# A change to a kernel

A Trainium2 kernel in raw Bass. Each change is traced through the code before it is run; then its result is given, and at the end why.

## The inputs

From the reference program:

~~~python
kernel_name = 'mk_prb_d1_jaxref_r8_616b84'
~~~

The reference program's inputs, by name, type and shape:

~~~text
L0_attn_x: float32 [4, 512, 128]
L0_attn_w_qkv: float32 [384, 128]
L0_attn_w_proj: float32 [128, 128]
L0_attn_b_proj: float32 [128]
L0_attn_rel_bias_table: float32 [32, 16]
L0_ffn_q_nw: float32 [255, 128]
L0_ffn_q_nb: float32 [255]
L0_ffn_q_w1: float32 [256, 128, 16]
L0_ffn_q_b1: float32 [256, 16]
L0_ffn_q_w2: float32 [256, 16, 128]
L0_ffn_q_b2: float32 [256, 128]
L0_ffn_k_nw: float32 [255, 128]
L0_ffn_k_nb: float32 [255]
L0_ffn_k_w1: float32 [256, 128, 16]
L0_ffn_k_b1: float32 [256, 16]
L0_ffn_k_w2: float32 [256, 16, 128]
L0_ffn_k_b2: float32 [256, 128]
L0_ffn_v_nw: float32 [255, 128]
L0_ffn_v_nb: float32 [255]
L0_ffn_v_w1: float32 [256, 128, 16]
L0_ffn_v_b1: float32 [256, 16]
L0_ffn_v_w2: float32 [256, 16, 128]
L0_ffn_v_b2: float32 [256, 128]
L0_ffn_f_nw: float32 [255, 128]
L0_ffn_f_nb: float32 [255]
L0_ffn_f_w1: float32 [256, 128, 16]
L0_ffn_f_b1: float32 [256, 16]
L0_ffn_f_w2: float32 [256, 16, 128]
L0_ffn_f_b2: float32 [256, 128]
~~~

## The kernel

This version passes the check below. Parts that the changes do not touch are left out, as marked.

~~~python
from contextlib import ExitStack
import concourse.bass as bass
from concourse import mybir
F32 = mybir.dt.float32
F32R = mybir.dt.float32r
BF16 = mybir.dt.bfloat16
I32 = mybir.dt.int32
ALU = mybir.AluOpType
ACT = mybir.ActivationFunctionType
X = mybir.AxisListType.X
P = 128
NB, NS = 4, 512
KT = NS // P
NT = NB * KT
H, D = 16, 8
HG = 4
HR = P // HG
NG = H // HG
BUCKETS = 32
SAT = 96
WIN = P + 2 * SAT
STRIP = 2 * NS - P
LEAVES, LW, NODES = 256, 16, 256
LB = P // LW
BLK = LEAVES // LB
TILES = NT + BLK
GT = 4
LOGIT_BANKS = (2, 3, 4, 5, 6, 7, 0, 1)
GROUPS = TILES // GT
GPS = GROUPS // NG
NTREE = 3
TF = 3
ROW = P + 1
WROW = 2 * P + 1
U = HG * KT
LAG = 4
SLOTS = U + LAG
WEIGH_AT = 5
STAGES = [(1, "x0"), (3, "h0"), (5, "m0"), (6, "x1"), (8, "y0"), (9, "h1"), (11, "m1"), (13, "x2"), (15, "y1"),
          (17, "h2"), (18, "m2"), (19, "y2")]
EPS_LN, EPS_SD = 1e-5, 1e-5
LOWEST = -3.0e38
C_ID, C_LQ, C_LK, C_HEAD, C_ONE, C_LEAF, C_B8, C_T, C_REV, C_N = 0, 128, 129, 130, 134, 138, 139, 171, 219, 347
CREDIT = {"ks": 1, "km": 1, "max": 2, "acc": 1, "osb": 1, "pv": 8, "p2": 17, "ot": 1, "pr": 1, "at": 1, "ex": 2,
          "yl": 1, "hr": 1, "hh": 1, "hm": 1, "mk": 1, "yy": 1, "st": 16,
          "f_xs": 2, "f_h": 2, "f_hr": 2, "f_hm": 2, "f_y": 2, "f_yl": 2, "f_st0": 16, "f_st1": 16}
FG = 4
F_PE = "x0 x1 h0 m0 x2 h1 m1 x3 y0 h2 m2 y1 h3 m3 y2 y3".split()
F_DVE = "x0 x1 x2 m0 x3 m1 y0 m2 y1 m3 y2 y3".split()
def window(kt):
    return max(0, P * kt - SAT), min(NS, P * kt + P + SAT)
def stages(tree, g, at):
    return [] if tree is None else [(what[0], GPS * g + int(what[1])) for slot_, what in STAGES if slot_ == at]
def backward(a):
    (step, n), (one, cols) = a.ap
    return bass.AP(tensor=a.tensor, offset=a.offset + one * (cols - 1), ap=[[step, n], [-one, cols]])
def build(nc, x, wq, wk, wv, wp, bp, table, onehot, cf, cb, nw, nb, wl, b2, out):
    bias_hi = nc.dram_tensor("bias_hi", [H, 2 * NS], F32).ap()
    bias_lo = nc.dram_tensor("bias_lo", [H, 2 * NS], F32).ap()
    bias_bf = nc.dram_tensor("bias_bf", [H, 2 * NS], BF16).ap()
    xs = [nc.dram_tensor(f"xs{t}", [TILES * P, ROW], F32).ap() for t in range(2)]
    ys = [nc.dram_tensor(f"ys{t}", [TILES * P, P], F32).ap() for t in range(NTREE)]
    ctx = ExitStack()
    with ctx:
        def sb(name, shape, dt=F32):
            return ctx.enter_context(nc.sbuf_tensor(name, shape, dt))
        xnT = sb("xnT", [P, NB * NS])
        u_hi = sb("u_hi", [P, H, WIN], F32R)
        u_lo = sb("u_lo", [P, H, WIN], F32R)
        strip = sb("strip", [P, H, STRIP], BF16)
        qs = sb("qs", [P, 2, NS], F32R)
        km = sb("km", [P, 2, HG, NS], F32R)
        ks = sb("ks", [P, NS])
        pt = sb("pt", [P, 2, HG, NS])
        osb = sb("osb", [P, NS])
        v_all = sb("v_all", [P, NT, P])
        v_aug = sb("v_aug", [P, 2, KT, HG, HR])
        mx = sb("mx", [P, KT, P])
        att = sb("att", [P, KT, P])
        attT = sb("attT", [P, NS])
        acc = sb("acc", [P, NT, P])
        wq_s = sb("wq_s", [P, NG, P])
        wk_s = sb("wk_s", [P, NG, P])
        wv_s = sb("wv_s", [P, P])
        wp_s = sb("wp_s", [P, P])
        rc = sb("rc", [P, KT, HG])
        far = sb("far", [P, 2, H])
        cst = sb("cst", [P, C_N])
        rev_r = sb("rev_r", [P, P], F32R)
        cbt = sb("cbt", [P, 2, P], BF16)
        xr = sb("xr", [P, NT, ROW])
        yt = sb("yt", [P, NTREE, NT, P])
        xl = sb("xl", [P, 2, GT, ROW])
        wt = sb("wt", [P, 2, GT, WROW])
        xTs = sb("xTs", [P, GT, P])
        hr = sb("hr", [P, GT, P])
        hm = sb("hm", [P, GT, P])
        yl = sb("yl", [P, GT, P])
# ... lines 99 to 101 left out
        st = sb("st", [P, 8, NT])
        whole = sb("whole", [P, NT + BLK], I32)
        sm = sb("sm", [P, 5, TILES])
        flat = lambda a: a.rearrange("p a b -> p (a b)")
        t1, t2, t3 = flat(pt[:, 0]), flat(pt[:, 1]), flat(yt[:, 0])
        xn2T = flat(yt[:, 1])
        end = strip[:].rearrange("p a b -> p (a b)").bitcast(F32)
        tok = lambda a: a.rearrange("p (t c) -> p t c", c=P)
        f_hi = km[0:H, 0, 0:2].rearrange("p a b -> p (a b)")
        f_lo = km[0:H, 0, 2:4].rearrange("p a b -> p (a b)")
        f_bf = attT[0:H, :].bitcast(BF16)
        bpb = att[:, 0, :]
        tab_s = osb[0:BUCKETS, 0:H]
        b_ex, b_pT = (ks[:], flat(mx[:])), (osb[:], attT[:])
        f_wt = end[:, 0:FG * GT * WROW].rearrange("p (q t c) -> p q t c", q=FG, c=WROW)
        f_xl = end[:, FG * GT * WROW:FG * GT * (WROW + ROW)].rearrange("p (q t c) -> p q t c", q=FG, c=ROW)
        f_xTs, f_hr, f_hm, f_yl = (tuple(pt[:, k // 2, k % 2 * 2 + i].rearrange("p (t c) -> p t c", c=P)
                                         for i in range(2)) for k in range(4))
        ps = ctx.enter_context(nc.psum_tensor("ps", [P, 8, NS], F32))
        OB, WB = 4, 6
        BB = {"x": 5, "h": 5, "m": 7, "y": 7}
        PJ = (1, 0)
        bank = lambda i: ps[:, i, :]
        S = {n: ctx.enter_context(nc.semaphore(n)) for n in (
            "d_x d_c d_w d_u d_b d_f d_z d_n d_sc z_mx "
            "sl tick rt_in rt_out ones ln_sub ln_sq ln_out xT_ps xT_sb tab_ps tab_sb v_ps v_sb lg bit oh5 rk rt id wsc "
# ... lines 128 to 131 left out
        LD = [S["ld0"], S["ld1"]]
        FX, FW = ([S[f"{n}{q}"] for q in range(FG)] for n in ("fx", "fw"))
        FST = [S["f_st0"], S["f_st1"]]
        block = ctx.enter_context(nc.Block())
        def f_weights(eng, m, q, tiles):
            for k in tiles:
                e = eng.value_load(ew[0:1, bass.ds(m * GT + (TF * TILES + k), 1)], min_val=0, max_val=4 * BLK - 1)
                eng.dma_start(f_wt[:, q, k, :], wl[bass.ds(e, 1), :, :].rearrange("a p c -> p (a c)")).then_inc(FW[q], 16)
        @block.sync
        def _(sp):
            for n, k in CREDIT.items():
                sp.sem_inc(S[n], k)
            sp.dma_start(acc[:], x.rearrange("b (t p) c -> p (b t) c", p=P)).then_inc(S["d_x"], 16)
            sp.dma_start(cst[:], cf).then_inc(S["d_c"], 16)
            sp.dma_start(cbt[:], cb).then_inc(S["d_c"], 16)
            for i, t in enumerate((xTs, hr)):
                sp.dma_start(flat(t[0:BUCKETS]), onehot[:, i * NS:(i + 1) * NS]).then_inc(S["d_f"], 16)
            sp.dma_start(tab_s, table).then_inc(S["d_f"], 16)
            sp.dma_start(bpb, bass.AP(tensor=bp.tensor, offset=0, ap=[[0, P], [1, P]])).then_inc(S["d_w"], 16)
# ... lines 151 to 170 left out
            for dst, tab in ((u_hi, bias_hi), (u_lo, bias_lo)):
                sp.dma_start(dst[:].bitcast(F32), bass.AP(tensor=tab.tensor, offset=NS - P - SAT,
                                                          ap=[[1, P], [2 * NS, H], [1, WIN]])).then_inc(S["d_u"], 16)
            sp.dma_start(strip[:], bass.AP(tensor=bias_bf.tensor, offset=0,
                                           ap=[[1, P], [2 * NS, H], [1, STRIP]])).then_inc(S["d_u"], 16)
            def load(t, m, par, n):
                for k in range(GT):
                    e = sp.value_load(ew[0:1, bass.ds(n * GT + k, 1)], min_val=0, max_val=4 * BLK - 1)
                    sp.dma_start(wt[:, par, k, :], wl[bass.ds(e, 1), :, :].rearrange("a p c -> p (a c)")).then_inc(LD[par], 16)
                sp.dma_start(xl[:, par], xs[t % 2][bass.ds(m * GT * P, GT * P), :].rearrange("(t p) c -> p t c", p=P)
                             ).then_inc(LD[par], 16)
            def store(t, m, n):
                sp.wait_ge(S["yl"], n + 1 + CREDIT["yl"])
                sp.dma_start(ys[t][bass.ds(m * GT * P, GT * P), :].rearrange("(t p) c -> p t c", p=P), yl[:]
                             ).then_inc(S["st"], 16)
            def tree(t, n0, following):
                with sp.Fori(0, GROUPS // 2 - 1) as i:
                    for par in range(2):
# ... lines 189 to 198 left out
            def f_rows(m, q):
                sp.dma_start(f_xl[:, q], xs[TF % 2][bass.ds(m * GT * P, GT * P), :].rearrange("(t p) c -> p t c", p=P)
                             ).then_inc(FX[q], 16)
# ... lines 202 to 205 left out
            for t in range(NTREE):
                tree(t, t * GROUPS, t + 1 if t + 1 < NTREE else None)
            sp.wait_ge(S["max"], U * NB * NG + CREDIT["max"])
            sp.dma_start(end[:, 0:NODES], nw[:, TF, :]).then_inc(S["d_n"], 16)
            sp.dma_start(end[:, NODES:2 * NODES], bass.AP(tensor=nb.tensor, offset=TF * NODES, ap=[[0, P], [1, NODES]])
# ... lines 211 to 217 left out
            def f_store(m, q):
                sp.wait_ge(S["f_yl"], m + 1 + CREDIT["f_yl"])
                sp.dma_start(ys[0][bass.ds(m * GT * P, GT * P), :].rearrange("(t p) c -> p t c", p=P), f_yl[q % 2]
                             ).then_inc(FST[q % 2], 16)
# ... lines 222 to 231 left out
            for b in range(NB):
                sp.wait_ge(S[f"g_o{b}"], 16 * KT)
                sp.dma_start(out[b].rearrange("(t p) c -> p t c", p=P), acc[:, b * KT:(b + 1) * KT, :]).then_inc(S["d_out"], 16)
            sp.wait_ge(S["d_out"], 16 * NB)
        @block.gpsimd
        def _(pool):
            pool.memset(flat(mx[:]), 0.0).then_inc(S["z_mx"], 1)
            pool.memset(xr[:, :, P:ROW], 0.0).then_inc(S["ones"], 1)
            pool.memset(v_aug[:].rearrange("p a b c d -> p (a b c d)"), 1.0).then_inc(S["ones"], 1)
            def scatter(t):
                pool.wait_ge(S["sl"], t + 1)
                if t >= 2:
                    pool.wait_ge(S["mk"], GROUPS * (t - 1) + CREDIT["mk"])
                for k in range(NT):
                    pool.indirect_dma_start(out=xs[t % 2][:, :], out_offset=bass.IndirectOffsetOnAxis(ap=slot[:, t, k:k + 1], axis=0),
                                            in_=xr[:, k, :], in_offset=None).then_inc(S["d_sc"], 16)
                pool.wait_ge(S["d_sc"], 16 * NT * (t + 1))
            def fetch(dst, src, idx, op, done):
                pool.indirect_dma_start(out=dst, out_offset=None, in_=src[:, :],
                                        in_offset=bass.IndirectOffsetOnAxis(ap=idx, axis=0), compute_op=op).then_inc(done, 16)
            def gather_b2(t):
                for k in range(NT):
                    fetch(yt[:, t, k, :], b2, leaf[:, t, k:k + 1], ALU.bypass, S["g_b"])
            def gather(t):
                pool.wait_ge(S["g_b"], 16 * NT * (t + 1))
                pool.wait_ge(S["st"], 16 * GROUPS * (t + 1) + CREDIT["st"])
                for k in range(NT):
                    fetch(yt[:, t, k, :], ys[t], slot[:, t, k:k + 1], ALU.add, S["g_y"])
                pool.wait_ge(S["g_y"], 16 * NT * (t + 1))
            pool.wait_ge(S["d_z"], 32)
            scatter(0)
            scatter(1)
            pool.wait_ge(S["id"], NTREE)
            gather_b2(0)
            gather_b2(1)
# ... lines 267 to 280 left out
        def _(dve):
            V = nc.vector
            count = [0]
            def then(ins):
                count[0] += 1
                ins.then_inc(S["dv"], 1)
                dve.wait_ge(S["dv"], count[0])
            col = lambda c, n=1: cst[:, c:c + n]
            lg_bank = lambda k: bank(k).rearrange("p (t n) -> p t n", n=NODES)
            def norm(src, dst, k, diff, sq):
                then(V.tensor_reduce(st[:, k, :], src, X, ALU.add))
                then(V.tensor_scalar(st[:, k, :], st[:, k, :], -1.0 / P, None, ALU.mult))
                V.tensor_tensor(diff, src, st[:, k, :].unsqueeze(2).to_broadcast([P, NT, P]), ALU.add).then_inc(S["ln_sub"], 1)
                dve.wait_ge(S["ln_sq"], k // 2 + 1)
                then(V.tensor_reduce(st[:, k + 1, :], sq, X, ALU.add))
            def inverse_root(k, nth):
                v, r, e = st[:, k, :], st[:, 6, :], st[:, 7, :]
                dve.wait_ge(S["rt_in"], nth)
                dve.wait_ge(S["rt_out"], nth)
                then(V.reciprocal(r, st[:, 5, :]))
                then(V.tensor_tensor(e, r, r, ALU.mult))
                then(V.tensor_tensor(e, e, v, ALU.mult))
                then(V.tensor_scalar(e, e, -0.5, 1.5, ALU.mult, ALU.add))
                then(V.tensor_tensor(v, r, e, ALU.mult))
            dve.wait_ge(S["d_x"], 16)
            norm(acc[:], None, 0, tok(t1), tok(t2))
            V.tensor_scalar(st[:, 1, :], st[:, 1, :], 1.0 / P, EPS_LN, ALU.mult, ALU.add).then_inc(S["rt_in"], 1)
            inverse_root(1, 1)
            V.tensor_tensor(tok(t1), tok(t1), st[:, 1, :].unsqueeze(2).to_broadcast([P, NT, P]), ALU.mult).then_inc(S["ln_out"], 1)
            dve.wait_ge(S["ln_out"], 1)
            norm(tok(t1), None, 2, tok(t3), tok(t2))
            V.tensor_scalar(st[:, 3, :], st[:, 3, :], 1.0 / (P - 1), None, ALU.mult).then_inc(S["rt_in"], 1)
            dve.wait_ge(S["rt_out"], 2)
            then(V.tensor_scalar(st[:, 6, :], st[:, 5, :], 1e-18, None, ALU.max))
            then(V.reciprocal(st[:, 6, :], st[:, 6, :]))
            then(V.tensor_tensor(st[:, 6, :], st[:, 6, :], st[:, 3, :], ALU.mult))
            then(V.tensor_tensor(st[:, 6, :], st[:, 6, :], st[:, 5, :], ALU.add))
            V.tensor_scalar(st[:, 3, :], st[:, 6, :], 0.5, EPS_SD, ALU.mult, ALU.add).then_inc(S["rt_in"], 1)
            inverse_root(3, 3)
            V.tensor_tensor(xr[:, :, 0:P], tok(t3), st[:, 3, :].unsqueeze(2).to_broadcast([P, NT, P]), ALU.mult).then_inc(S["ln_out"], 1)
            dve.wait_ge(S["tab_ps"], 1)
            rev = ps[0:H, WB - 1:WB + 1, :]
# ... lines 323 to 329 left out
            V.tensor_copy(rev_r[:], col(C_REV, P)).then_inc(S["wsc"], 1)
            V.tensor_scalar(wq_s[:], wq_s[:], float(D) ** -0.5, None, ALU.mult).then_inc(S["wsc"], 1)
            V.tensor_tensor(acc[:], acc[:], bpb.unsqueeze(1).to_broadcast([P, NT, P]), ALU.add).then_inc(S["wsc"], 1)
            dve.wait_ge(S["ones"], 2)
            def route(t, nbv, bits, work):
# ... lines 335 to 377 left out
                V.tensor_tensor(rows, bank(0).rearrange("p (t n) -> p t n", n=BLK),
                                c(1).unsqueeze(1).to_broadcast([P, NT, BLK]), ALU.add).then_inc(S["rt"], 1)
                dve.wait_ge(S["rt"], t + 1)
                then(V.tensor_tensor(rows, rows, here, ALU.mult))
                then(V.tensor_reduce(st[:, 5, :], rows, X, ALU.add))
                V.tensor_copy(slot[:, t, :], st[:, 5, :])
                if t:
                    dve.wait_ge(S["d_sc"], 16 * NT * t)
                V.tensor_copy(xr[:, :, P], whole[:, 0:NT]).then_inc(S["sl"], 1)
                past = wb[:, 62 * NT:62 * NT + TILES * BLK].rearrange("p (t n) -> p t n", n=BLK)
                then(V.tensor_tensor(past, c(3).unsqueeze(1).to_broadcast([P, TILES, BLK]),
# ... lines 389 to 400 left out
            def split_q(n, par):
                dve.wait_ge(S["h"], 2 * n + 2)
                V.scalar_tensor_tensor(qs[:, par], qs[:, par].bitcast(F32), col(C_LQ), bank(PJ[0]), ALU.mult, ALU.add
                                       ).then_inc(S["qs"], 1)
            def split_k(n, par):
                dve.wait_ge(S["h"], 2 * n + 1)
                dve.wait_ge(S["km"], HG * n + 1)
                V.scalar_tensor_tensor(ks[:], ks[:], col(C_LK), bank(PJ[1]), ALU.mult, ALU.add).then_inc(S["ks"], 1)
                dve.wait_ge(S["ks"], n + 1 + CREDIT["ks"])
                for j in range(HG):
                    V.tensor_scalar(km[:, par, j], ks[:], col(C_HEAD + j), col(C_ONE + j), ALU.mult, ALU.add
                                    ).then_inc(S["km"], 1)
            def row_max(n, g, u):
                qt, j = divmod(u, HG)
                dve.wait_ge(S["p1"], U * n + u + 1)
                dve.sem_inc(S["tick"], 1)
                b0 = P * qt
                V.tensor_tensor_reduce(out=bank(u % 2), in0=bank(u % 2), in1=strip[:, HG * g + j, b0:b0 + NS],
                                       scale=1.0, scalar=LOWEST, op0=ALU.add, op1=ALU.max,
                                       accum_out=mx[:, qt, HR * j + 24:HR * j + 25]).then_inc(S["max"], 1)
            def sub_max(n, par):
                dve.wait_ge(S["mt"], n + 1)
                V.tensor_tensor(qs[:, par], qs[:, par].bitcast(F32), bank(WB), ALU.subtract).then_inc(S["qs2"], 1)
            def normalise(n, b, g):
                dve.wait_ge(S["ot"], n + 1 + CREDIT["ot"])
                if g == 0:
                    dve.wait_ge(S["at"], b + CREDIT["at"])
                o = bank(WB).rearrange("p (t j r) -> p t j r", t=KT, r=HR)
                V.reciprocal(rc[:], o[:, :, :, D]).then_inc(S["rc"], 1)
                dve.wait_ge(S["rc"], n + 1)
                a = att[:, :, g * HG * D:(g + 1) * HG * D].rearrange("p t (j d) -> p t j d", d=D)
                V.tensor_tensor(a, o[:, :, :, 0:D], rc[:].unsqueeze(3).to_broadcast([P, KT, HG, D]), ALU.mult
                                ).then_inc(S["norm"], 1)
            def add_out(b):
                dve.wait_ge(S["pr"], b + 1 + CREDIT["pr"])
                a = acc[:, bass.ds(b * KT, KT), :]
                V.tensor_tensor(a, a, bank(WB).rearrange("p (t c) -> p t c", c=P), ALU.add).then_inc(S["acc"], 1)
            def stage(k, n):
                if k == "m":
                    dve.wait_ge(S["mk"], n + 1 + CREDIT["mk"])
                    dve.wait_ge(S["hr"], n + 1 + CREDIT["hr"])
                    dve.wait_ge(S["yy"], n + CREDIT["yy"])
                    V.scalar_tensor_tensor(flat(hm[:]), bank(BB[k]), col(C_LEAF), flat(hr[:]), ALU.is_equal, ALU.mult
                                           ).then_inc(S["hm"], 1)
                elif k == "y":
                    dve.wait_ge(S["yy"], n + 1 + CREDIT["yy"])
                    dve.wait_ge(S["st"], 16 * n + CREDIT["st"])
                    V.tensor_copy(flat(yl[:]), bank(BB[k])).then_inc(S["yl"], 1)
            def step(b, g, nxt, tree):
                n = b * NG + g
                par = g % 2
                sub_max(n, par)
                if nxt:
                    split_k(n + 1, 1 - par)
                    split_q(n + 1, 1 - par)
                if g > 0:
                    normalise(n - 1, b, g - 1)
                for slot_ in range(SLOTS):
                    if slot_ >= LAG and nxt:
                        row_max(n + 1, nxt[1], slot_ - LAG)
                    for k, i in stages(tree, g, slot_):
                        stage(k, tree * GROUPS + i)
                if g == NG - 1:
                    normalise(n, b, g)
                    add_out(b)
            dve.wait_ge(S["d_u"], 48)
            split_k(0, 0)
            split_q(0, 0)
            dve.wait_ge(S["d_z"], 32)
            for u in range(U):
                row_max(0, 0, u)
            with dve.Fori(0, NTREE) as b:
                for g in range(NG):
                    step(b, g, (b, g + 1) if g + 1 < NG else (b + 1, 0), b)
            for g in range(NG):
                step(NB - 1, g, (NB - 1, g + 1) if g + 1 < NG else None, None)
            for i in range(NT + 3):
                if i < NT:
                    dve.wait_ge(S["s_ps"], i + 1)
                    V.tensor_reduce(st[:, 6, i:i + 1], bank(i % 2), X, ALU.max, negate=True).then_inc(S["s_mx"], 1)
                if i >= 3:
                    r = i - 3
                    dve.wait_ge(S["o_ps"], r + 1)
                    then(V.reciprocal(st[:, 7, r:r + 1], st[:, 5, r:r + 1]))
                    V.scalar_tensor_tensor(xr[:, r, 0:P], ps[:, OB + r % KT, 0:P], st[:, 7, r:r + 1],
                                           xr[:, r, 0:P], ALU.mult, ALU.add).then_inc(S["y_sb"], 1)
            dve.wait_ge(S["y_sb"], NT)
            V.tensor_tensor(acc[:], acc[:], xr[:, :, 0:P], ALU.add).then_inc(S["y_add"], 1)
            dve.wait_ge(S["d_n"], 64)
            nbf = end[:, NODES:2 * NODES]
            then(V.tensor_scalar(nbf, nbf, -1.0, None, ALU.mult))
            bits_f = end[:, 1024:3072].bitcast(BF16).rearrange("p (t n) -> p t n", n=NODES)
            route(TF, nbf, bits_f, end[:, 3072:5120])
            with dve.Fori(0, GROUPS // FG) as i:
                for what in F_DVE:
                    q = int(what[1])
                    m, par = i * FG + q, q % 2
                    if what[0] == "x":
                        dve.wait_ge(S["f_x"], m + 1)
                        dve.wait_ge(S["f_h"], m - 1 + CREDIT["f_h"])
                        V.tensor_copy(flat(f_xTs[par]), bank(par)).then_inc(S["f_xs"], 1)
                    elif what[0] == "m":
                        dve.wait_ge(S["f_m"], m + 1)
# ... lines 504 to 507 left out
                    else:
                        dve.wait_ge(S["f_y"], m + 1 + CREDIT["f_y"])
                        dve.wait_ge(FST[par], i * (16 * FG // 2) + (16 * (q // 2) + CREDIT["f_st0"]))
                        V.tensor_copy(flat(f_yl[par]), bank(6 + par)).then_inc(S["f_yl"], 1)
        @block.scalar
        def _(act):
            A = nc.scalar
            def root(nth, k):
                act.wait_ge(S["rt_in"], nth)
                A.activation(st[:, 5, :], st[:, k, :], ACT.Sqrt).then_inc(S["rt_out"], 1)
            for k, (src, dst) in enumerate(((t1, t2), (t3, t2))):
                act.wait_ge(S["ln_sub"], k + 1)
# ... lines 520 to 525 left out
            for k in range(4):
                act.wait_ge(S["xT_ps"], k + 1)
                A.activation(xnT[:, k * NS:(k + 1) * NS], bank(k), ACT.Copy).then_inc(S["xT_sb"], 1)
            for k in range(4):
                act.wait_ge(S["v_ps"], k + 1)
                A.activation(flat(v_all[:, 4 * k:4 * k + 4, :]), bank(k), ACT.Copy).then_inc(S["v_sb"], 1)
            for k in range(4):
                act.wait_ge(S["xT_ps"], 4 + k + 1)
                A.activation(xn2T[:, k * NS:(k + 1) * NS], bank(4 + k), ACT.Copy).then_inc(S["xT_sb"], 1)
            def high(n, which, par):
                act.wait_ge(S["proj"], 2 * n + 2 - which)
                if which == 0:
                    act.wait_ge(S["p2"], U * n + 1)
                    A.activation(qs[:, par], bank(PJ[0]), ACT.Copy).then_inc(S["h"], 1)
                else:
                    act.wait_ge(S["km"], HG * n + 1)
                    A.activation(ks[:].bitcast(F32R), bank(PJ[1]), ACT.Copy).then_inc(S["h"], 1)
            def values(n, b, g, par):
                act.wait_ge(S["pv"], KT * n + 4)
                A.activation(v_aug[:, par, :, :, 0:D],
                             v_all[:, bass.ds(b * KT, KT), g * HG * D:(g + 1) * HG * D].rearrange("p t (j d) -> p t j d", d=D),
                             ACT.Copy).then_inc(S["vr"], 1)
            def exps(n, g, u):
                kt, j = divmod(u, HG)
                act.wait_ge(S["p2"], U * n + u + 1 + CREDIT["p2"])
                act.wait_ge(S["pv"], KT * n + kt - 1 + CREDIT["pv"])
                lo, hi = window(kt)
                cuts = [(a, b_, c) for a, b_, c in ((0, lo, far[:, 1, HG * g + j:HG * g + j + 1]), (lo, hi, 0.0),
                                                    (hi, NS, far[:, 0, HG * g + j:HG * g + j + 1])) if b_ > a]
                for a, b_, c in cuts:
                    last = A.activation(pt[:, kt % 2, j, a:b_], ps[:, 2 + u % 2, a:b_], ACT.Exp, bias=c)
                last.then_inc(S["ex"], 1)
            def stage(k, n, par):
                if k == "x":
                    act.wait_ge(S["xT"], n + 1)
                    act.wait_ge(S["hh"], n + CREDIT["hh"])
                    A.activation(flat(xTs[:]), bank(BB[k]), ACT.Copy).then_inc(S["xTs"], 1)
                elif k == "h":
                    act.wait_ge(S["hh"], n + 1 + CREDIT["hh"])
                    act.wait_ge(S["hm"], n + CREDIT["hm"])
                    for i in range(GT):
                        last = A.activation(hr[:, i, :], ps[:, BB[k], i * P:(i + 1) * P], ACT.Relu, bias=wt[:, par, i, 2 * P:WROW])
                    last.then_inc(S["hr"], 1)
            def step(b, g, nxt, tree):
                n = b * NG + g
                if nxt:
                    high(n + 1, 1, 1 - g % 2)
                for slot_ in range(SLOTS):
                    if slot_ < U:
                        exps(n, g, slot_)
                    if slot_ == 0 and nxt:
                        high(n + 1, 0, 1 - g % 2)
                    if slot_ == 10 and nxt:
                        values(n + 1, nxt[0], nxt[1], (g + 1) % 2)
                    for k, i in stages(tree, g, slot_):
                        stage(k, tree * GROUPS + i, i % 2)
                act.wait_ge(S["pv"], KT * n + KT + CREDIT["pv"])
                act.wait_ge(S["ot"], n + CREDIT["ot"])
                A.activation(osb[:], bank(OB), ACT.Copy).then_inc(S["osb"], 1)
                if g == NG - 1:
                    act.wait_ge(S["at"], b + 1 + CREDIT["at"])
                    act.wait_ge(S["pr"], b + CREDIT["pr"])
                    A.activation(attT[:], bank(WB), ACT.Copy).then_inc(S["ats"], 1)
            act.wait_ge(S["ones"], 2)
            high(0, 1, 0)
            high(0, 0, 0)
            values(0, 0, 0, 0)
            act.wait_ge(S["d_b"], 48)
            act.wait_ge(S["wsc"], 3)
            with act.Fori(0, NTREE) as b:
                for g in range(NG):
                    step(b, g, (b, g + 1) if g + 1 < NG else (b + 1, 0), b)
            for g in range(NG):
                step(NB - 1, g, (NB - 1, g + 1) if g + 1 < NG else None, None)
            for t in range(8):
                act.wait_ge(S["t_ps"], t + 1)
                A.activation(flat(pt[:, t % 2])[:, t // 2 * NS:(t // 2 + 1) * NS], bank(t % 8), ACT.Copy,
                             scale=float(P) ** -0.5 if t % 2 == 0 else 1.0).then_inc(S["t_sb"], 1)
            for i in range(NT + 1):
                if i < NT:
                    act.wait_ge(S["s_mx"], i + 1)
                    if i >= 2:
                        act.wait_ge(S["pT_ps"], i - 1)
                    A.activation(b_ex[i % 2], bank(i % 2), ACT.Exp, bias=st[:, 6, i:i + 1], accum_out=st[:, 5, i:i + 1]
                                 ).then_inc(S["s_ex"], 1)
                if i >= 1:
                    act.wait_ge(S["pT_ps"], i)
                    if i >= 3:
                        act.wait_ge(S["o_ps"], i - 2)
                    A.activation(b_pT[(i - 1) % 2], bank(2 + (i - 1) % 2), ACT.Copy).then_inc(S["pT_sb"], 1)
            for k in range(4):
                act.wait_ge(S["xT_ps"], 8 + k + 1)
                A.activation(xnT[:, k * NS:(k + 1) * NS], bank(4 + k), ACT.Copy).then_inc(S["xT_sb"], 1)
            def f_hidden(i, q):
                m = i * FG + q
                act.wait_ge(S["f_h"], m + 1 + CREDIT["f_h"])
                act.wait_ge(S["f_hm"], m - 1 + CREDIT["f_hm"])
                for k in range(GT):
                    last = A.activation(f_hr[q % 2][:, k, :], ps[:, 2 + q % 2, k * P:(k + 1) * P], ACT.Gelu,
                                        bias=f_wt[:, q, k, 2 * P:WROW])
                last.then_inc(S["f_hr"], 1)
            def f_next(i, q):
                act.wait_ge(S["f_y"], i * FG + (q + 1 + CREDIT["f_y"]))
                f_weights(act, i * FG + (q + FG), q, range(GT // 2, GT))
# ... lines 630 to 639 left out
        def _(pe):
            T = nc.tensor
# ... lines 642 to 650 left out
            def transposes(src, b0, done):
                for k in range(4):
                    for i in range(4):
                        last = T.transpose(quarter(b0 + k, i), src(4 * k + i), ident)
                    last.then_inc(S[done], 1)
# ... lines 656 to 665 left out
            def logits(src, w, banks=LOGIT_BANKS):
                for k in banks:
                    for i in range(2):
                        last = T.matmul(ps[:, k, i * NODES:(i + 1) * NODES], src[:, (2 * k + i) * P:(2 * k + i + 1) * P], w,
                                        start=True, stop=True)
                    last.then_inc(S["lg"], 1)
            def ranks(t, work):
                wb = work.bitcast(BF16)
                o = wb[:, 30 * NT:62 * NT].rearrange("p (t n) -> p t n", n=BLK)
                tri, ones = cbt[:, 0], cbt[:, 1]
                pe.wait_ge(S["oh5"], t + 1)
                T.matmul(bank(0), tri, wb[:, 30 * NT:62 * NT], start=True, stop=False)
                for i in range(NT - 1):
                    T.matmul(ps[:, 0, (i + 1) * BLK:], ones, o[:, i:i + 1, :].to_broadcast([P, NT - 1 - i, BLK]),
                             start=False, stop=i == NT - 2)
                for i in range(NT):
                    last = T.matmul(ps[:, 1, 0:BLK], ones, o[:, i, :], start=i == 0, stop=i == NT - 1)
                last.then_inc(S["rk"], 1)
# ... lines 684 to 697 left out
            def project(n, b, g, which):
                T.matmul(bank(PJ[which]), (wq_s, wk_s)[which][:, g, :], xnT[:, bass.ds(b * NS, NS)], start=True, stop=True
                         ).then_inc(S["proj"], 1)
            def scores_q(n, u, par):
                qt, j = divmod(u, HG)
                if u == 0:
                    pe.wait_ge(S["qs"], n + 1)
                if u < HG:
                    pe.wait_ge(S["km"], HG * n + j + 1 + CREDIT["km"])
                pe.wait_ge(S["max"], U * n + u - 1 + CREDIT["max"])
                T.matmul(bank(u % 2), qs[:, par, qt * P:(qt + 1) * P], backward(km[:, par, j, :]), start=True, stop=True
                         ).then_inc(S["p1"], 1)
            def scores_k(n, g, u, par):
                kt, j = divmod(u, HG)
                if u == 0:
                    pe.wait_ge(S["qs2"], n + 1)
                pe.wait_ge(S["ex"], U * n + u - 1 + CREDIT["ex"])
                lo, hi = window(kt)
                u0 = lo - P * kt + SAT
                T.matmul(bank(2 + u % 2), km[:, par, j, kt * P:(kt + 1) * P], qs[:, par, :], start=True, stop=False)
                for half, stop in ((u_hi, False), (u_lo, True)):
                    last = T.matmul(ps[:, 2 + u % 2, lo:hi], rev_r[:], half[:, HG * g + j, u0:u0 + hi - lo], start=False, stop=stop)
                last.then_inc(S["p2"], 1)
            def weigh(n, kt, par):
                pe.wait_ge(S["ex"], U * n + HG * kt + HG + CREDIT["ex"])
                if kt == 0:
                    pe.wait_ge(S["vr"], n + 1)
                    pe.wait_ge(S["osb"], n + CREDIT["osb"])
                for j in range(HG):
                    last = T.matmul(ps[HR * j:HR * j + HR, OB, :], v_aug[:, par, kt, j, :], pt[:, kt % 2, j, :],
                                    start=kt == 0, stop=kt == KT - 1)
                last.then_inc(S["pv"], 1)
            def max_rows(n, b, g):
                pe.wait_ge(S["max"], U * n + U + CREDIT["max"])
                if g == 0:
                    pe.wait_ge(S["acc"], b + CREDIT["acc"])
                elif g == 1:
                    pe.wait_ge(S["qs2"], n)
                else:
                    pe.wait_ge(S["norm"], n - 1)
                for k in range(KT):
                    last = T.transpose(quarter(WB, k), mx[:, k, :], ident)
                last.then_inc(S["mt"], 1)
            def tokens_first(n, g_is_last):
                pe.wait_ge(S["osb"], n + 1 + CREDIT["osb"])
                if g_is_last:
                    pe.wait_ge(S["norm"], n)
                else:
                    pe.wait_ge(S["qs2"], n + 2)
                for k in range(KT):
                    last = T.transpose(quarter(WB, k), osb[:, k * P:(k + 1) * P], ident)
                last.then_inc(S["ot"], 1)
            def output(b):
                pe.wait_ge(S["norm"], b * NG + NG)
                for k in range(KT):
                    last = T.transpose(quarter(WB, k), att[:, k, :], ident)
                last.then_inc(S["at"], 1)
                pe.wait_ge(S["ats"], b + 1)
                for k in range(KT):
                    last = T.matmul(quarter(WB, k), attT[:, k * P:(k + 1) * P], wp_s[:], start=True, stop=True)
                last.then_inc(S["pr"], 1)
            def stage(k, n, half, par):
                if k == "x":
                    pe.wait_ge(LD[par], half * (16 * (GT + 1)) + 16 * (GT + 1))
                    pe.wait_ge(S["hr"], n + CREDIT["hr"])
                    for i in range(GT):
                        last = T.transpose(quarter(BB[k], i), xl[:, par, i, 0:P], ident)
                    last.then_inc(S["xT"], 1)
                elif k == "h":
                    pe.wait_ge(S["xTs"], n + 1)
                    for i in range(GT):
                        last = T.matmul(quarter(BB[k], i), wt[:, par, i, 0:P], xTs[:, i, :], start=True, stop=True)
                    last.then_inc(S["hh"], 1)
                elif k == "m":
                    pe.wait_ge(S["yl"], n + CREDIT["yl"])
                    for i in range(GT):
                        last = T.transpose(quarter(BB[k], i), xl[:, par, i, P:ROW].to_broadcast([P, P]), ident)
                    last.then_inc(S["mk"], 1)
                else:
                    pe.wait_ge(S["hm"], n + 1 + CREDIT["hm"])
                    for i in range(GT):
                        last = T.matmul(quarter(BB[k], i), hm[:, i, :], wt[:, par, i, P:2 * P], start=True, stop=True)
                    last.then_inc(S["yy"], 1)
            def step(b, g, nxt, tree):
                n = b * NG + g
                par = g % 2
                max_rows(n, b, g)
                if nxt:
                    project(n + 1, nxt[0], nxt[1], 1)
                for slot_ in range(SLOTS):
                    if slot_ < U:
                        scores_k(n, g, slot_, par)
                    if slot_ == 0 and nxt:
                        project(n + 1, nxt[0], nxt[1], 0)
                    if slot_ == 2 and g > 0:
                        tokens_first(n - 1, False)
                    if slot_ >= LAG and nxt:
                        scores_q(n + 1, slot_ - LAG, 1 - par)
                    if slot_ >= WEIGH_AT and (slot_ - WEIGH_AT) % HG == 0:
                        weigh(n, (slot_ - WEIGH_AT) // HG, par)
                    for k, i in stages(tree, g, slot_):
                        stage(k, tree * GROUPS + i, tree * (GROUPS // 2) + i // 2, i % 2)
                if g == NG - 1:
                    tokens_first(n, True)
                    output(b)
            pe.wait_ge(S["wsc"], 3)
            pe.wait_ge(S["rt"], NTREE)
            project(0, 0, 0, 1)
            project(0, 0, 0, 0)
            for u in range(U):
                scores_q(0, u, 0)
            pe.wait_ge(S["d_u"], 48)
            with pe.Fori(0, NTREE) as b:
                for g in range(NG):
                    step(b, g, (b, g + 1) if g + 1 < NG else (b + 1, 0), b)
            for g in range(NG):
                step(NB - 1, g, (NB - 1, g + 1) if g + 1 < NG else None, None)
            pe.wait_ge(S["acc"], NB + CREDIT["acc"])
            pe.wait_ge(S["g_y"], 16 * NT * 3)
            pe.wait_ge(S["yl"], NTREE * GROUPS + CREDIT["yl"])
            for t in range(8):
                for i in range(KT):
                    last = T.transpose(quarter(t, i), yt[:, t % 2, t // 2 * KT + i, :], ident)
                last.then_inc(S["t_ps"], 1)
            pe.wait_ge(S["t_sb"], 8)
            qT, kT = flat(pt[:, 0]), flat(pt[:, 1])
            def b_scores(i):
                if i >= 2:
                    pe.wait_ge(S["s_ex"], i - 1)
                T.matmul(bank(i % 2), qT[:, i * P:(i + 1) * P], kT[:, i // KT * NS:(i // KT + 1) * NS], start=True, stop=True
                         ).then_inc(S["s_ps"], 1)
            def b_weigh(i):
                pe.wait_ge(S["pT_sb"], i + 1)
                if i >= KT:
                    pe.wait_ge(S["y_sb"], i - KT + 1)
                for k in range(KT):
                    last = T.matmul(quarter(OB + i % KT, 0), b_pT[i % 2][:, k * P:(k + 1) * P], yt[:, 2, i // KT * KT + k, :],
                                    start=k == 0, stop=k == KT - 1)
                last.then_inc(S["o_ps"], 1)
            b_scores(0)
            b_scores(1)
            for i in range(NT):
                pe.wait_ge(S["s_ex"], i + 1)
                if i >= 2:
                    pe.wait_ge(S["pT_sb"], i - 1)
                for k in range(KT):
                    last = T.transpose(quarter(2 + i % 2, k), b_ex[i % 2][:, k * P:(k + 1) * P], ident)
                last.then_inc(S["pT_ps"], 1)
                if i + 2 < NT:
                    b_scores(i + 2)
                if i >= 1:
                    b_weigh(i - 1)
            b_weigh(NT - 1)
            pe.wait_ge(S["y_sb"], NT)
            transposes(lambda i: xr[:, i, 0:P], 4, "xT_ps")
            pe.wait_ge(S["xT_sb"], 12)
            pe.wait_ge(S["d_n"], 64)
            logits(xnT, end[:, 0:NODES])
            ranks(TF, end[:, 3072:5120])
            pe.wait_ge(S["rt"], TF + 1)
            with pe.Fori(0, GROUPS // FG) as i:
                for what in F_PE:
                    q = int(what[1])
                    m, par = i * FG + q, q % 2
                    if what[0] == "x":
# ... lines 863 to 885 left out
def bucket_of(distance):
    import numpy as np
    edges = np.array([1, 2, 3, 4, 5, 6, 7, 8, 12, 16, 23, 32, 46, 64, 91])
    return (distance > 0) * (BUCKETS // 2) + np.searchsorted(edges, np.abs(distance), side="right")
# ... lines 890 to 907 left out
def kernel(**inp):
# ... lines 909 to 915 left out
    def spread(w_part, parts):
        o = np.zeros((P, NG, HG, HR), np.float32)
        v = w_part.T.reshape(P, NG, HG, D)
        for k in range(parts):
            o[:, :, :, k * D:(k + 1) * D] = v
        return o.reshape(P, NG, P)
# ... lines 922 to 941 left out
    args = [nc.dram_tensor(f"in_{k}", v.shape, mybir.dt.from_np(v.dtype), kind="ExternalInput").ap() for k, v in arrays.items()]
    out = nc.dram_tensor("out", (NB, NS, P), F32, kind="ExternalOutput").ap()
# ... lines 944 to 947 left out
~~~

## The check

Each version is built for the chip and then run in the instruction-level simulator with its race detector on. The run must end, and the outputs must be finite and agree with the reference within bounds. A version can fail by a data race, a semaphore race, a deadlock, NaN or inf, wrong values, a read of memory that it has not written, or a refusal by the build. The simulator fills memory that was never written with NaN and refuses most reads of bytes that still belong to an earlier tile.

## Change 1, to the kernel above

~~~diff
--- before.py
+++ after.py
@@ -47,6 +47,13 @@
 FG = 4
 F_PE = "x0 x1 h0 m0 x2 h1 m1 x3 y0 h2 m2 y1 h3 m3 y2 y3".split()
 F_DVE = "x0 x1 x2 m0 x3 m1 y0 m2 y1 m3 y2 y3".split()
+QK_AT = (1, 3, 5, 7, 9, 11, 13, 15)
+ATT_TILES = (0, 5, 5, 6)
+ATT_PE, ATT_DVE, ATT_ACT = {"s": 0, "p": 2, "o": 3}, {"s": 0, "o": 4}, {"s": 1, "p": 2}
+def attend(delays, tree, g, at):
+    if tree is not None:
+        return []
+    return [(k, sum(ATT_TILES[:g]) + r) for r in range(ATT_TILES[g]) for k, d in delays.items() if 3 * r + d == at]
 def window(kt):
     return max(0, P * kt - SAT), min(NS, P * kt + P + SAT)
 def stages(tree, g, at):
@@ -75,6 +82,7 @@
         osb = sb("osb", [P, NS])
         v_all = sb("v_all", [P, NT, P])
         v_aug = sb("v_aug", [P, 2, KT, HG, HR])
+        b_pT = sb("b_pT", [P, NS])
         mx = sb("mx", [P, KT, P])
         att = sb("att", [P, KT, P])
         attT = sb("attT", [P, NS])
@@ -112,7 +120,9 @@
         f_bf = attT[0:H, :].bitcast(BF16)
         bpb = att[:, 0, :]
         tab_s = osb[0:BUCKETS, 0:H]
-        b_ex, b_pT = (ks[:], flat(mx[:])), (osb[:], attT[:])
+        qT = [flat(t[:]) for t in (xTs, hr, hm, yl)]
+        kT = wt[:].rearrange("p a b c -> p (a b c)")
+        b_ex = [xl[:].rearrange("p a b c -> p (a b c)")[:, i * NS:(i + 1) * NS] for i in range(2)]
         f_wt = end[:, 0:FG * GT * WROW].rearrange("p (q t c) -> p q t c", q=FG, c=WROW)
         f_xl = end[:, FG * GT * WROW:FG * GT * (WROW + ROW)].rearrange("p (q t c) -> p q t c", q=FG, c=ROW)
         f_xTs, f_hr, f_hm, f_yl = (tuple(pt[:, k // 2, k % 2 * 2 + i].rearrange("p (t c) -> p t c", c=P)
@@ -446,6 +456,15 @@
                     dve.wait_ge(S["yy"], n + 1 + CREDIT["yy"])
                     dve.wait_ge(S["st"], 16 * n + CREDIT["st"])
                     V.tensor_copy(flat(yl[:]), bank(BB[k])).then_inc(S["yl"], 1)
+            def attention(k, i):
+                if k == "s":
+                    dve.wait_ge(S["s_ps"], i + 1)
+                    V.tensor_reduce(st[:, 6, i:i + 1], bank(BB["x"]), X, ALU.max, negate=True).then_inc(S["s_mx"], 1)
+                else:
+                    dve.wait_ge(S["o_ps"], i + 1)
+                    then(V.reciprocal(st[:, 7, i:i + 1], st[:, 5, i:i + 1]))
+                    V.scalar_tensor_tensor(xr[:, i, 0:P], ps[:, BB["m"], 0:P], st[:, 7, i:i + 1], xr[:, i, 0:P],
+                                           ALU.mult, ALU.add).then_inc(S["y_sb"], 1)
             def step(b, g, nxt, tree):
                 n = b * NG + g
                 par = g % 2
@@ -460,6 +479,8 @@
                         row_max(n + 1, nxt[1], slot_ - LAG)
                     for k, i in stages(tree, g, slot_):
                         stage(k, tree * GROUPS + i)
+                    for k, i in attend(ATT_DVE, tree, g, slot_):
+                        attention(k, i)
                 if g == NG - 1:
                     normalise(n, b, g)
                     add_out(b)
@@ -474,16 +495,6 @@
                     step(b, g, (b, g + 1) if g + 1 < NG else (b + 1, 0), b)
             for g in range(NG):
                 step(NB - 1, g, (NB - 1, g + 1) if g + 1 < NG else None, None)
-            for i in range(NT + 3):
-                if i < NT:
-                    dve.wait_ge(S["s_ps"], i + 1)
-                    V.tensor_reduce(st[:, 6, i:i + 1], bank(i % 2), X, ALU.max, negate=True).then_inc(S["s_mx"], 1)
-                if i >= 3:
-                    r = i - 3
-                    dve.wait_ge(S["o_ps"], r + 1)
-                    then(V.reciprocal(st[:, 7, r:r + 1], st[:, 5, r:r + 1]))
-                    V.scalar_tensor_tensor(xr[:, r, 0:P], ps[:, OB + r % KT, 0:P], st[:, 7, r:r + 1],
-                                           xr[:, r, 0:P], ALU.mult, ALU.add).then_inc(S["y_sb"], 1)
             dve.wait_ge(S["y_sb"], NT)
             V.tensor_tensor(acc[:], acc[:], xr[:, :, 0:P], ALU.add).then_inc(S["y_add"], 1)
             dve.wait_ge(S["d_n"], 64)
@@ -566,6 +577,25 @@
                     for i in range(GT):
                         last = A.activation(hr[:, i, :], ps[:, BB[k], i * P:(i + 1) * P], ACT.Relu, bias=wt[:, par, i, 2 * P:WROW])
                     last.then_inc(S["hr"], 1)
+            def qk_out(t):
+                act.wait_ge(S["t_ps"], t + 1)
+                if t == 0:
+                    act.wait_ge(S["st"], 16 * NTREE * GROUPS + CREDIT["st"])
+                b_ = t // 2
+                A.activation(kT[:, b_ * NS:(b_ + 1) * NS] if t % 2 else qT[b_], bank(BB["xm"[t % 2]]), ACT.Copy,
+                             scale=1.0 if t % 2 else float(P) ** -0.5).then_inc(S["t_sb"], 1)
+            def attention(k, i):
+                if k == "s":
+                    act.wait_ge(S["s_mx"], i + 1)
+                    if i >= 2:
+                        act.wait_ge(S["pT_ps"], i - 1)
+                    A.activation(b_ex[i % 2], bank(BB["x"]), ACT.Exp, bias=st[:, 6, i:i + 1], accum_out=st[:, 5, i:i + 1]
+                                 ).then_inc(S["s_ex"], 1)
+                else:
+                    act.wait_ge(S["pT_ps"], i + 1)
+                    if i >= 1:
+                        act.wait_ge(S["o_ps"], i)
+                    A.activation(b_pT[:], bank(BB["m"]), ACT.Copy).then_inc(S["pT_sb"], 1)
             def step(b, g, nxt, tree):
                 n = b * NG + g
                 if nxt:
@@ -579,6 +609,10 @@
                         values(n + 1, nxt[0], nxt[1], (g + 1) % 2)
                     for k, i in stages(tree, g, slot_):
                         stage(k, tree * GROUPS + i, i % 2)
+                    for k, i in attend(ATT_ACT, tree, g, slot_):
+                        attention(k, i)
+                    if tree is None and g == 0 and slot_ in QK_AT:
+                        qk_out(QK_AT.index(slot_))
                 act.wait_ge(S["pv"], KT * n + KT + CREDIT["pv"])
                 act.wait_ge(S["ot"], n + CREDIT["ot"])
                 A.activation(osb[:], bank(OB), ACT.Copy).then_inc(S["osb"], 1)
@@ -597,22 +631,6 @@
                     step(b, g, (b, g + 1) if g + 1 < NG else (b + 1, 0), b)
             for g in range(NG):
                 step(NB - 1, g, (NB - 1, g + 1) if g + 1 < NG else None, None)
-            for t in range(8):
-                act.wait_ge(S["t_ps"], t + 1)
-                A.activation(flat(pt[:, t % 2])[:, t // 2 * NS:(t // 2 + 1) * NS], bank(t % 8), ACT.Copy,
-                             scale=float(P) ** -0.5 if t % 2 == 0 else 1.0).then_inc(S["t_sb"], 1)
-            for i in range(NT + 1):
-                if i < NT:
-                    act.wait_ge(S["s_mx"], i + 1)
-                    if i >= 2:
-                        act.wait_ge(S["pT_ps"], i - 1)
-                    A.activation(b_ex[i % 2], bank(i % 2), ACT.Exp, bias=st[:, 6, i:i + 1], accum_out=st[:, 5, i:i + 1]
-                                 ).then_inc(S["s_ex"], 1)
-                if i >= 1:
-                    act.wait_ge(S["pT_ps"], i)
-                    if i >= 3:
-                        act.wait_ge(S["o_ps"], i - 2)
-                    A.activation(b_pT[(i - 1) % 2], bank(2 + (i - 1) % 2), ACT.Copy).then_inc(S["pT_sb"], 1)
             for k in range(4):
                 act.wait_ge(S["xT_ps"], 8 + k + 1)
                 A.activation(xnT[:, k * NS:(k + 1) * NS], bank(4 + k), ACT.Copy).then_inc(S["xT_sb"], 1)
@@ -778,6 +796,40 @@
                     for i in range(GT):
                         last = T.matmul(quarter(BB[k], i), hm[:, i, :], wt[:, par, i, P:2 * P], start=True, stop=True)
                     last.then_inc(S["yy"], 1)
+            def qk_in(t):
+                if t == 0:
+                    pe.wait_ge(S["hr"], NTREE * GROUPS + CREDIT["hr"])
+                    pe.wait_ge(S["yl"], NTREE * GROUPS + CREDIT["yl"])
+                    pe.wait_ge(S["g_y"], 16 * NT * 2)
+                if t >= 2:
+                    pe.wait_ge(S["t_sb"], t - 1)
+                for i in range(KT):
+                    last = T.transpose(quarter(BB["xm"[t % 2]], i), yt[:, t % 2, t // 2 * KT + i, :], ident)
+                last.then_inc(S["t_ps"], 1)
+            def attention(k, i):
+                b_, c = divmod(i, KT)
+                if k == "s":
+                    if i == 0:
+                        pe.wait_ge(S["t_sb"], 2 * NB)
+                    else:
+                        pe.wait_ge(S["s_ex"], i)
+                    T.matmul(bank(BB["x"]), qT[b_][:, c * P:(c + 1) * P], kT[:, b_ * NS:(b_ + 1) * NS], start=True, stop=True
+                             ).then_inc(S["s_ps"], 1)
+                elif k == "p":
+                    pe.wait_ge(S["s_ex"], i + 1)
+                    if i >= 1:
+                        pe.wait_ge(S["y_sb"], i)
+                    for k_ in range(KT):
+                        last = T.transpose(quarter(BB["m"], k_), b_ex[i % 2][:, k_ * P:(k_ + 1) * P], ident)
+                    last.then_inc(S["pT_ps"], 1)
+                else:
+                    pe.wait_ge(S["pT_sb"], i + 1)
+                    if i == 0:
+                        pe.wait_ge(S["g_y"], 16 * NT * 3)
+                    for k_ in range(KT):
+                        last = T.matmul(quarter(BB["m"], 0), b_pT[:, k_ * P:(k_ + 1) * P], yt[:, 2, b_ * KT + k_, :],
+                                        start=k_ == 0, stop=k_ == KT - 1)
+                    last.then_inc(S["o_ps"], 1)
             def step(b, g, nxt, tree):
                 n = b * NG + g
                 par = g % 2
@@ -797,6 +849,10 @@
                         weigh(n, (slot_ - WEIGH_AT) // HG, par)
                     for k, i in stages(tree, g, slot_):
                         stage(k, tree * GROUPS + i, tree * (GROUPS // 2) + i // 2, i % 2)
+                    for k, i in reversed(attend(ATT_PE, tree, g, slot_)):
+                        attention(k, i)
+                    if tree is None and g == 0 and slot_ in QK_AT:
+                        qk_in(QK_AT.index(slot_))
                 if g == NG - 1:
                     tokens_first(n, True)
                     output(b)
@@ -813,41 +869,6 @@
             for g in range(NG):
                 step(NB - 1, g, (NB - 1, g + 1) if g + 1 < NG else None, None)
             pe.wait_ge(S["acc"], NB + CREDIT["acc"])
-            pe.wait_ge(S["g_y"], 16 * NT * 3)
-            pe.wait_ge(S["yl"], NTREE * GROUPS + CREDIT["yl"])
-            for t in range(8):
-                for i in range(KT):
-                    last = T.transpose(quarter(t, i), yt[:, t % 2, t // 2 * KT + i, :], ident)
-                last.then_inc(S["t_ps"], 1)
-            pe.wait_ge(S["t_sb"], 8)
-            qT, kT = flat(pt[:, 0]), flat(pt[:, 1])
-            def b_scores(i):
-                if i >= 2:
-                    pe.wait_ge(S["s_ex"], i - 1)
-                T.matmul(bank(i % 2), qT[:, i * P:(i + 1) * P], kT[:, i // KT * NS:(i // KT + 1) * NS], start=True, stop=True
-                         ).then_inc(S["s_ps"], 1)
-            def b_weigh(i):
-                pe.wait_ge(S["pT_sb"], i + 1)
-                if i >= KT:
-                    pe.wait_ge(S["y_sb"], i - KT + 1)
-                for k in range(KT):
-                    last = T.matmul(quarter(OB + i % KT, 0), b_pT[i % 2][:, k * P:(k + 1) * P], yt[:, 2, i // KT * KT + k, :],
-                                    start=k == 0, stop=k == KT - 1)
-                last.then_inc(S["o_ps"], 1)
-            b_scores(0)
-            b_scores(1)
-            for i in range(NT):
-                pe.wait_ge(S["s_ex"], i + 1)
-                if i >= 2:
-                    pe.wait_ge(S["pT_sb"], i - 1)
-                for k in range(KT):
-                    last = T.transpose(quarter(2 + i % 2, k), b_ex[i % 2][:, k * P:(k + 1) * P], ident)
-                last.then_inc(S["pT_ps"], 1)
-                if i + 2 < NT:
-                    b_scores(i + 2)
-                if i >= 1:
-                    b_weigh(i - 1)
-            b_weigh(NT - 1)
             pe.wait_ge(S["y_sb"], NT)
             transposes(lambda i: xr[:, i, 0:P], 4, "xT_ps")
             pe.wait_ge(S["xT_sb"], 12)
~~~

### Trace

1. The diff by hunk.
   - Constants: `QK_AT` (eight odd slots), `ATT_TILES` (0,5,5,6), and per-engine delays with `attend`, active only where `tree is None`.
   - SBUF: new `b_pT` of NS fp32 = 2048 bytes per partition.
   - Aliases: `qT` = xTs, hr, hm, yl; `kT` = flat `wt`; `b_ex` = two NS slices of flat `xl`. The tuple `b_ex, b_pT = ...` goes.
   - DVE: `attention` "s" (bank 5 to st[:,6]) and "o" (bank 7 to xr). The old 19-trip loop is removed.
   - ACT: `qk_out`, `attention` "s" and "p". Two old loops are removed.
   - PE: `qk_in`, `attention` "s", "p", "o". The old block and its waits on g_y, yl and t_sb are removed.

2. Shapes. NB=4, KT=4, NT=16, BLK=LEAVES/LB=256/8=32, TILES=48, GROUPS=12, GPS=3, U=16, SLOTS=20. `xTs` is [P,4,128], 512 columns flat, so each `qT[b]` holds one batch. `wt` is 2·4·257=2056 columns and kT needs 2048. `xl` is 2·4·129=1032 columns and b_ex needs 1024. All fit. ATT_TILES sums to 16 = NT. Growth is 2 KiB; the total cannot be formed because lines 99 to 101 are left out.

3. Slots. PE "s" of r at 3r, "p" at 3r+2, "o" at 3r+3. For six tiles, r=5: 15, 17, 18. DVE "o" at 3·5+4=19, the last slot. ACT "p" at 17. For five tiles, r=4: "o" on DVE at 16. Every operation is emitted, since SLOTS=20.

4. PE order at a shared slot. At slot 3 with r=0 "o" and r=1 "s", the list is r-major: (o,0), (s,1). `reversed` issues (s,1) and then (o,0). "s" of 1 waits s_ex≥1, raised by exp 0, so bank 5 is free. DVE slot 3 runs s(1), slot 4 o(0). ACT slot 4 runs s(1), after p(0) at slot 2.

5. Do engine orders close into a cycle with the head work? PE "p" of 0 at slot 2 waits s_ex≥1, which ACT emits at slot 1 after exps(1). exps(1) waits p2 of u=1, which PE issued at slot 1. DVE s(0) at slot 0 precedes row_max, which starts at slot 4. PE "o" of 0 at slot 3 waits pT_sb≥1, from ACT slot 2 after exps(2), fed by PE slot 2. The PE scores_k of slot 2 is issued before its "p". ACT "p" waits pT_ps≥1, which PE raises at slot 2. DVE o(0) at slot 4 comes after row_max(0) of slot 4, whose scores_q PE issues at slot 4. PE p(1) at slot 5 waits y_sb≥1 from DVE slot 4. PE scores_q(2) at slot 6 waits for row_max 0, satisfied at DVE slot 4. PE slot 5 `weigh(0)` waits ex of exps 3, ACT slot 3. No backward dependency appears.

6. Last group g=3: nxt is None, so row_max and scores_q stop. ATT 6: DVE normalise(n-1) precedes its slots and waits `ot` of tokens_first at PE slot 2. PE "s" at slot 0 is issued earlier and waits only s_ex of i=9. Then PE slot 2 runs tokens_first before "p"; it needs osb from ACT's end of the previous step and qs2≥n+2. For g=3 tokens_first(14) needs qs2≥16, sub_max of this step, satisfied by `mt` at step start. DVE s(10) follows normalise, and PE p(10) at slot 2 follows tokens_first. No loop.

7. Group 0 conversions. PE slot 1 `qk_in(0)` waits hr≥NTREE·GROUPS+1, yl≥36+1 and g_y≥512. Does hr's starting credit match? Stage "x" waits `n + CREDIT["hr"]`, so hr = 1+count, and 37 means all 36 hidden stages are done. g_y 512 covers gathers of trees 0 and 1. For the later ones, t=1 goes to bank 7, t=0 to bank 5. Bank 7's last reader is the "y" copy, closed by yl≥37. Bank 5's last reader is ACT Relu, closed by hr.

8. Gather of tree 1 needs `st`, `g_b` and slot data; pool order is left out. It does not need group 0 of b=3 by the printed lines. After tree 1, pool also runs tree 2 work; g_y for tree 2 is 768, awaited at "o" of i=0 in g=1.

9. qk_out(0) writes qT[0]=xTs. The last reader of xTs is PE "h" of n=35, implied by hh before hr. `hr` (qT[1], t=2) is read by DVE "m", before yl. `hm` (t=4) is read by PE "y", before yl. `yl` (t=6) is read by store DMAs; ACT waits st≥16·36+16=592 at t=0, and st starts at 16, so this is all 36 stores. kT over `wt`: read by PE "y" matmuls, closed by yl≥37 through t_ps, and by ACT bias reads, same engine, with hr awaited by PE. `wt` is written by sync loads; does a load for a fourth tree reach it? `tree(t, ..., None)` for t=2 has no following. The TF loads go to `f_wt`, in `end`.

10. `xl` and b_ex: read by PE transposes "x" and "m", closed by mk before hm and yl. Tree 2's last loads were awaited through LD.

11. Was the data in yt[:,0:2] stable? yt[:,1] was xn2T and t3 was flat(yt[:,0]); both were overwritten by gathers before, and yt[:,2] likewise. The gather_b2 lines ordering is partly left out, unchanged.

12. PE `qk_in(t)` for t≥2 waits t_sb≥t-1: t=2 needs t_sb≥1, evacuation of t=0 in bank 5. Last t=7 needs 6, i.e. t=5. ACT slot 3 runs qk_out(1), so PE slot 5 needs only ACT slot 1. "s" of 0 waits t_sb≥8, so bank 5 (t=6) and bank 7 (t=7) are drained.

13. Bank 7 in the main loop: scores_k uses 2 and 3, OB 4, WB 6, PJ 1 and 0. Banks 5 and 7 are free in the last batch. `rev` used bank 5 long before.

14. Bank 7 chain: "p" writes transposes, ACT copies with pT_sb, "o" waits pT_sb≥i+1 and overwrites a quarter of it, DVE reads, y_sb gates "p" of i+1. Closed. Bank 5: matmul s, DVE max s_mx, ACT exp s_ex, next s. DVE and ACT reads are ordered by s_mx.

15. b_pT: ACT "p" of i waits o_ps≥i. b_ex: ACT "s" of i waits pT_ps≥i-1, i.e. transposes of i-2 done. ACT accum st[:,5,i] is read by DVE after o_ps, which follows s_ex. st[:,5]'s earlier users in `route` are done, and route's TF call comes after. st[:,6] and st[:,7] rows are likewise idle.

16. xr as target: DVE "o" writes xr[:, i, 0:P] while `scatter` DMAs read `xr[:, k, :]`. Formerly PE waited for g_y of tree 2 first; now "o" of i=0 still waits 768, after scatter 2. The last scatter for the TF rows comes only after the TF route. Closed.

17. The wait on acc. qT, kT no longer sit in `pt`, and ks, mx, osb, attT are no longer borrowed, so head work need not end first. Later users: the f_ phase reuses `pt` (f_xTs, f_hr, f_hm, f_yl) and `end` over strip, gated by `max`. PE still waits acc and y_sb≥16. xnT is rewritten by ACT after xT_ps≥9, behind y_sb. The transposes there use banks 4 to 7; bank 4's osb copy and bank 6's add_out are behind the acc wait.

18. Sync's nw load into `end` waits only max: strip's last row_max. The f loads are likewise in `end`; left-out lines hold their remaining waits. Does route's use of `bank(0)` and logits over all eight banks stay ordered? PE waited xT_sb≥12, acc and y_sb. Banks 2 and 3 were last read by ACT exps; these precede `pv`, osb, hence acc. Banks 0 and 1 by row_max and split, older on DVE, with PE holding acc from that DVE. Closed.

19. Low-level operands: `ident` transposes of fp32 match earlier use. ACT writes to qT and kT are fp32, and PE reads are fp32. The matmul on bank 5 covers 512 columns, one bank. `then` inside DVE uses `count`; but `then` was also used after the Fori in the old block, so counts agree as long as it stays outside Fori. `step` is called in Fori with `tree=b`, where `attend` returns an empty list, so no `then` there. `tree is None` in the four steps after the Fori only.

20. The semaphore waits meet single producers: t_sb, s_ex and pT_sb come from ACT, s_mx and y_sb from DVE, s_ps, pT_ps and o_ps from PE, g_y from pool. The `st` wait of 592 requires the total; earlier stores share it across in-flight DMAs, but the full sum leaves no partial ambiguity.

21. Weighing: the riskiest new access is qT[3] and kT over buffers still used by tree 2, closed by `act.wait_ge(S["st"], 16 * NTREE * GROUPS + CREDIT["st"])` and the `hr` and `yl` waits in `qk_in(0)`. Remaining doubt is the SBUF total and the left-out pool and route lines. The forecast is a pass.

Verdict before the run: it passes the check (chance of passing: 80 in 100).

### Result

The version failed with a data race.

~~~text
RaceCondition: Single-core race (core 0)
READ(acc) without proper synchronization with prior op WRITE(acc) which is DVE instruction #946, but this READ is only synchronized with DVE instructions through #945.
Prior Instruction I-3552 : DVE TensorTensor wait:S[pr]>=5 out=[dt.float32@acc_set+1536:[[2048, 128], [1, 512]]] in=[dt.float32@acc_set+1536:[[2048, 128], [1, 512]], dt.float32@ps_set+3072:[[4096, 128], [1, 512]]] op=AluOpType.add  update:S[acc]++1
Current Instruction I-3554 : DVE TensorTensor wait:S[y_sb]>=16 out=[dt.float32@acc_set:[[2048, 128], [1, 2048]]] in=[dt.float32@acc_set:[[2048, 128], [1, 2048]], dt.float32@xr_set:[[2064, 128], [129, 16], [1, 128]]] op=AluOpType.add  update:S[y_add]++1
~~~

## Trying a fix

The message pairs two DVE instructions. I-3552, instruction #946, is `add_out` of the last batch: it waits `pr` at 5, writes the slice at acc_set+1536 and increments `acc`. I-3554 reads all of `acc` after only `y_sb` at 16, raised by the last attention "o", which slot 19 issues before `normalise` and `add_out`; the wait reaches only #945. Previously PE waited `acc` at NB + 1 = 5 before the attention, so all 16 `y_sb` increments followed #946. Moving the attention into `step` removed that order, and the PE wait kept after it cannot hold back DVE. DVE must await the completion of its own `add_out`: `acc` at 5. The wait belongs directly before the full-width add, since `y_sb` has no later producer that could carry the order. The other printed users after the loops follow waits that cover them.

~~~diff
--- before.py
+++ after.py
@@ -496,4 +496,5 @@
             for g in range(NG):
                 step(NB - 1, g, (NB - 1, g + 1) if g + 1 < NG else None, None)
+            dve.wait_ge(S["acc"], NB + CREDIT["acc"])
             dve.wait_ge(S["y_sb"], NT)
             V.tensor_tensor(acc[:], acc[:], xr[:, :, 0:P], ALU.add).then_inc(S["y_add"], 1)
~~~

`acc` starts at 1 and each of the four `add_out` calls adds 1, so the wait at 5 is reachable and covers every slice. The producer stands earlier in DVE order and needs nothing from later DVE work, so no cycle arises. No later increment of `acc` is printed, and no memory is added. The remaining risk is a second fault behind the first, in the left-out pool, route or f_ lines; a pass is likely. Chance of passing: 87 in 100.

The patched version passed the check.

The run confirms that waiting for `acc` at 5 before the final add cures the race; the patched version was not run on a chip. It gives up no part of the change, as the attention stays in `step`. One statement in the cause is false: "the wait reaches only #945". The `y_sb` wait reaches the slot-19 write; `normalise` issues a reciprocal and a multiply after it, and the `pr` chain through `norm` covers those.

## Why change 1 failed

The deciding rule is that DVE program order does not make a read-after-write safe without a semaphore; the Trainium skill's VectorE page states it. Before the change, PE's wait stood upstream of `o_ps` and so of `y_sb`. That page measured stale tails of the preceding write; here the reader passes 1536 older columns before the written ones, so harm on a chip is unclear.

The trace in hindsight. Step 17 went wrong. It said "head work need not end first" and then "PE still waits acc and y_sb≥16", crediting PE's wait although the full-width reader of `acc` is a DVE instruction. It never asked what orders DVE's own final add after `add_out(3)`.

The printed code showed it: in `step`, `add_out(b)` comes after the slot loop, and step 3 had already placed the last "o" in slot 19.

Step 1 listed PE's removed waits on `g_y`, `yl` and `t_sb`, but no step listed the order that the surviving `acc` wait had given to `y_sb` while the attention block stood below it. Step 21 ranked `qT[3]` and `kT` as the riskiest new access and missed this one.

To carry over. When work is moved ahead of another engine's wait, check which later same-engine pairs that wait had ordered through the moved work's semaphores. On DVE, a read of what the preceding instruction wrote needs a wait that covers that write or an explicit drain between the two.
